# A change to a kernel

A Trainium2 kernel in raw Bass. Each change is traced through the code before it is run; then its result is given, and at the end why.

## The inputs

The reference program's inputs, by name, type and shape:

~~~text
x: float32 [6250, 128]
src: int32 [106250]
dst: int32 [106250]
edge_attr_3: float32 [106250, 3]
edge_attr_64: float32 [106250, 64]
edge_weight: float32 [106250]
L0_gnn_virt_h: float32 [1, 128]
L0_gnn_virt_edge_index: int32 [2, 1]
L0_gnn_Wq: float32 [128, 128]
L0_gnn_bq: float32 [128]
L0_gnn_Wk: float32 [128, 128]
L0_gnn_bk: float32 [128]
L0_gnn_Wv: float32 [128, 128]
L0_gnn_bv: float32 [128]
L1_gnn_W1n: float32 [128, 128]
L1_gnn_b1n: float32 [128]
L1_gnn_W2n: float32 [128, 128]
L1_gnn_b2n: float32 [128]
L1_gnn_W1e: float32 [64, 128]
L1_gnn_b1e: float32 [128]
L1_gnn_W2e: float32 [128, 128]
L1_gnn_b2e: float32 [128]
L1_gnn_gin_eps: float32 []
L1_gnn_rms_w: float32 [128]
L2_gnn_W_up0: float32 [32, 32]
L2_gnn_W_up1: float32 [32, 32]
L2_gnn_mlp_w0: float32 [8, 64]
L2_gnn_mlp_b0: float32 [64]
L2_gnn_mlp_w1: float32 [64, 64]
L2_gnn_mlp_b1: float32 [64]
L2_gnn_mlp_w2: float32 [64, 128]
L2_gnn_mlp_b2: float32 [128]
L2_gnn_W_out0: float32 [64, 32]
L2_gnn_W_out1: float32 [64, 32]
L3_gnn_W_src: float32 [128, 128]
L3_gnn_b_src: float32 [128]
L3_gnn_W_dst: float32 [128, 128]
L3_gnn_b_dst: float32 [128]
L3_gnn_W_v: float32 [128, 128]
L3_gnn_b_v: float32 [128]
~~~

## The kernel

This version passes the check below. Parts that the changes do not touch are left out, as marked.

~~~python
import itertools
from contextlib import ExitStack
import concourse.bass as bass
from concourse import mybir
P = 128
N_NODES = 6250
N_EDGES = 106250
D = 128
BLOCK = 4
STREAMS = 4
X_TILES = 12
N_TILES = -(-N_NODES // P)
GROUP = 4
N_GROUPS = -(-N_EDGES // (P * GROUP))
N_CHUNKS = GROUP * N_GROUPS
USED = -(-N_EDGES // P)
ROUND = 10
SPAN = 5
CHUNK_TILES = -(-N_CHUNKS // P)
# ... lines 20 to 25 stand in the diff
REST = N_NODES - FULL_TILES * P
HEADS0, HDIM0 = 8, 16
ED = 64
MUL, NB, RH = 32, 8, 64
SQ3 = 3.0 ** 0.5
AVG = 16.0
FAR = 1 << 20
STEP = 2.0 ** 106
LOW = -3.0e38
LN_EPS = 1e-5
RMS_EPS = 1.1920929e-07
F32 = mybir.dt.float32
I32 = mybir.dt.int32
BF16 = mybir.dt.bfloat16
ALU = mybir.AluOpType
ACT = mybir.ActivationFunctionType
AX = mybir.AxisListType
DVE_ENGINE = mybir.EngineType.DVE
PE_ENGINE = mybir.EngineType.PE
SP_ENGINE = mybir.EngineType.SP
ACT_ENGINE = mybir.EngineType.Activation
ds = bass.ds
HAND_OVER = 0.15
A_NODE = "destinations are numbers of nodes"
ZS = HEADS0 + 1
W0 = ZS + D
W2 = 2 * D
W = 2 * D
class Counter:
    def __init__(self, sem, by=1, base=0):
        self.sem, self.by, self.base, self.at, self.per, self.round = sem, by, base, 0, 0, 0
    def did(self, instruction):
        instruction.then_inc(self.sem, self.by)
        self.at += self.by
        return self, self.at
def wait(engine, *marks):
    last = {}
    for counter, at in marks:
        last[counter] = max(at, last.get(counter, 0))
    for counter, at in last.items():
        engine.wait_ge(counter.sem, counter.round * counter.per + (counter.base + at))
class Phase(ExitStack):
    def __init__(self, nc, tag, earlier):
        super().__init__()
        self.nc, self.tag, self.sems, self.earlier = nc, tag, [], earlier
    def sb(self, name, shape, dt=F32):
        return self.enter_context(self.nc.sbuf_tensor(f"{self.tag}_{name}", shape, dt))
    def sem(self, name):
        self.sems.append(self.nc.alloc_semaphore(f"{self.tag}_{name}"))
        return self.sems[-1]
    def end(self):
        self.earlier.extend(self.sems)
    def clear_earlier(self):
        self.nc.clear_and_free_semaphores(self.earlier)
        self.earlier.clear()
class Group:
    def __init__(self, i, u, per_round=ROUND):
        self.i, self.u, self.n, self.per_round = i, u, i * per_round + u, per_round
        self.r2 = u % 2
        self.old = lambda k: not isinstance(self.n, int) or self.n >= k
    def at(self, k):
        return self.u % k
    def turn(self, k):
        return self.i * (self.per_round // k) + self.u // k
    def upto(self, k):
        return self.i * self.per_round + (self.u + k + 1)
def pipeline(nc, stages, per_round=ROUND, rounds=(2, N_GROUPS // ROUND)):
    depth = max(lag for lag, _ in stages)
    assert depth <= per_round
    def step(i, v):
        for lag, fn in stages:
            g = Group(i, v - lag, per_round)
            if isinstance(g.n, int) and not 0 <= g.n < N_GROUPS:
                continue
            fn(g)
    for s in range(rounds[0] * per_round):
        step(s // per_round, s % per_round)
    with nc.Fori(*rounds, hint_back_edge=True) as i:
        for v in range(per_round):
            step(i, v)
    for s in range(rounds[1] * per_round, N_GROUPS + depth):
        step(s // per_round, s % per_round)
def build(nc, a):
    PE, V, A, G, SP = nc.tensor, nc.vector, nc.scalar, nc.gpsimd, nc.sync
# ... lines 110 to 120 left out
    fdst_t = dram("fdst_t", [ROWS, D])
    kv_t = dram("kv_t", [N_TILES * P, 2 * D])
    x1_t = dram("x1_t", [N_TILES * P, D + 1])
    up_t = dram("up_t", [N_TILES * P, D])
    fsv_t = dram("fsv_t", [N_TILES * P, 2 * D])
# ... lines 126 to 129 left out
    def sb(ctx, name, shape, dt=F32):
        return ctx.enter_context(nc.sbuf_tensor(name, shape, dt))
    x = sb(root, "x", [P, N_TILES, D])
    acc = sb(root, "acc", [P, 2, ROWS])
    xt = sb(root, "xt", [P, N_TILES, D])
# ... lines 135 to 137 left out
    inv_root_deg = sb(root, "inv_root_deg", [P, N_TILES])
    w_sdv, b_sdv = (sb(root, n, [P, 3 * D]) for n in ("w_sdv", "b_sdv"))
# ... lines 140 to 150 left out
    def summed_tiles(half, tiles):
        return acc[:, half, tiles.start * P:tiles.stop * P].rearrange("p (t d) -> p t d", d=P)
# ... lines 153 to 160 left out
    own_made, w_qkv, b_qkv = [], w_sdv, b_sdv
    def tables(ctx, closing, loaded_x, loaded_kv, loaded_b, loaded_q, made_ident, cleared_x):
        make = counters(ctx)
        pe, v, act, g = make("pe"), make("v"), make("act"), make("g")
        dma = lambda name: make(name, 16)
# ... lines 166 to 201 left out
        for to, value in ((ones_col, 1.0), (ln_eps, LN_EPS), (rms_eps, RMS_EPS)):
# ... lines 203 to 205 left out
        G.affine_select(out=ident[:], in_=ident[:], compare_op=ALU.not_equal, fill=1.0,
                        base=0, pattern=[[-1, P]], channel_multiplier=1).then_inc(made_ident, 1)
        cleared = [g.did(G.memset(to[:], 0.0)) for to in (w_up, w_out)]
        cleared.append(g.did(G.memset(acc[:], 0.0)))
        wait(V, m1, m2)
        v.did(V.tensor_copy(node_iota[:], iota_i[:]))
        v.did(V.tensor_scalar(minus_node[:], node_i[:], -1.0, None, ALU.mult))
        first = sb(ctx, "first", [P, CHUNK_TILES, 1], I32)
# ... lines 214 to 220 left out
        m = v.did(V.tensor_scalar(first[:], ints[:, :, 1:2], N_NODES, None, ALU.min))
        wait(V, m)
        m_apart = v.did(V.tensor_tensor(apart[:], ints[:, :, 1:P + 1], first[:].to_broadcast([P, CHUNK_TILES, P]),
# ... lines 224 to 228 left out
        for n, (lo, (of, to, end, ready)) in enumerate(itertools.product((0, GROUP), turned)):
# ... lines 230 to 240 left out
            copied.append(v.did(V.tensor_copy(to[:, lo * P:end], to_bank[:, 0:end - lo * P])))
# ... lines 242 to 249 left out
        for table in (q_t, fdst_t):
            d_out.did(SP.dma_start(table[N_TILES * P:ROWS, :], zeros[:]))
        yield A, 1.0
        wait(A, m_step)
        m = act.did(A.activation(reset[:], step[:], ACT.Copy, scale=STEP))
# ... lines 255 to 259 left out
    def sliced(t, k):
        return t[:, 0:k.size]
    class Stream:
        def __init__(self, ctx, number, n_streams):
            self.ctx, self.number = ctx, number
            self.pe, self.v, self.act, self.g = (Counter(ctx.sem(f"{n}{number}")) for n in ("pe", "v", "act", "g"))
            self.out = Counter(ctx.sem(f"out{number}"), 16)
            self.small = self.sb("small", [P, 5, BLOCK])
            self.stats = self.sb("stats", [P, BLOCK, 6])
            self.mean_var = self.sb("mean_var", [P, BLOCK, 2])
            self.n_banks = 2 if n_streams <= STREAMS else 1
            self.bank = [bank[self.n_banks * number + n % self.n_banks] for n in range(2)]
        def sb(self, name, shape, dt=F32):
            return self.ctx.sb(f"{name}{self.number}", shape, dt)
        def start(self, block):
            self.first = block * BLOCK
            self.size = min(BLOCK, N_TILES - self.first)
            self.own = slice(self.first, self.first + self.size)
            self.last_block = [(c, c.at) for c in (self.pe, self.v, self.act, self.g) if c.at]
            self.last_out = [(self.out, self.out.at)] if self.out.at else []
            self.entered = []
        def enter(self, engine):
            if engine not in self.entered:
                self.entered.append(engine)
                wait(engine, *self.last_block)
        def rows_are_out(self, engine):
            wait(engine, *self.last_out)
        def flat(self, n):
            return self.bank[n][:, 0:self.size * P]
        def wide(self, n):
            return self.flat(n).rearrange("p (t d) -> p t d", d=P)
        def transpose(self, of, to, n, ready=()):
            yield PE, 0.14 * self.size
            self.enter(PE)
            wait(PE, *ready)
            for j in range(self.size):
                m = PE.transpose(self.bank[n][:, j * P:(j + 1) * P], of(j), ident[:])
            m = self.pe.did(m)
            yield A, 0.6
            self.enter(A)
            wait(A, m)
            return self.act.did(A.activation(sliced(to, self), self.wide(n), ACT.Copy))
        def project(self, pairs, n, ready):
            yield PE, 0.25 * self.size * len(pairs)
            wait(PE, *ready)
            for j in range(self.size):
                for k, (xt, w) in enumerate(pairs):
                    m = PE.matmul(self.bank[n][:, j * P:(j + 1) * P], xt[:, j, :], w,
                                  start=(k == 0), stop=(k == len(pairs) - 1))
            return self.pe.did(m)
        def inverse_root(self, of, factor, eps, ready):
            col, root_of = (self.small[:, n, 0:self.size] for n in (0, 1))
            yield A, 0.25
            self.enter(A)
            wait(A, *ready)
            m = self.act.did(A.activation(root_of, of, ACT.Sqrt, bias=eps[:], scale=factor))
            yield V, 0.25
            wait(V, m)
            return self.v.did(V.reciprocal(col, root_of))
        def layernorm(self, z, to, ready):
            yield V, 0.35 * self.size
            wait(V, *ready)
            for j in range(self.size):
                m = self.v.did(V.bn_stats(self.stats[:, j, :], z[:, j, :]))
            wait(V, m)
            for j in range(self.size):
                m = self.v.did(V.bn_aggr(self.mean_var[:, j, :], self.stats[:, j, :]))
            m = yield from self.inverse_root(self.mean_var[:, 0:self.size, 1], 1.0, ln_eps, [m])
            wait(V, m)
            m = self.v.did(V.scalar_tensor_tensor(out=self.small[:, 4, 0:self.size], in0=self.mean_var[:, 0:self.size, 0],
                                                  scalar=-1.0, in1=self.small[:, 0, 0:self.size], op0=ALU.mult,
                                                  op1=ALU.mult))
            yield A, 0.4 * self.size
            self.rows_are_out(A)
            wait(A, m)
            for j in range(self.size):
                m = self.act.did(A.activation(to(j), z[:, j, :], ACT.Identity, scale=self.small[:, 0, j:j + 1],
                                              bias=self.small[:, 4, j:j + 1]))
            return m
        def project2(self, xt, ready, w, bias, to):
            done = []
            for j in range(0, self.size, 2):
                n = min(2, self.size - j)
                ps = self.bank[1 - j // 2 % 2]
                yield PE, 0.45 * n
                wait(PE, *(ready if j < 2 * self.n_banks else done[-1:]))
                for k in range(n):
                    m = PE.matmul(ps[:, k * 2 * D:(k + 1) * 2 * D], xt(j + k), w, start=True, stop=True)
                m = self.pe.did(m)
                yield V, 0.35 * n
                if j == 0:
                    self.enter(V)
                    self.rows_are_out(V)
                wait(V, m)
# ... lines 354 to 367 stand in the diff
            chains = ([also(ctx, closing)] if also else []) + [blocks(k, make(k)) for k in streams]
            upcoming = [next(chain) for chain in chains]
            chain_free, engine_free = [also_begin] * bool(also) + [begin] * n_streams, {e: 0.0 for e in ENGINES}
            while any(upcoming):
                at, _, s = min((max(chain_free[s], engine_free[step[0]]), age(s), s)
                               for s, step in enumerate(upcoming) if step)
                engine, weight = upcoming[s]
                engine_free[engine] = at + weight
                chain_free[s] = at + weight + HAND_OVER
                upcoming[s] = next(chains[s], None)
            if late:
                for e in (PE, V):
                    wait(e, *[(c, c.at) for k in streams for c in (k.pe, k.v, k.act)])
                late(ctx)
            for k in streams:
                for e in ENGINES:
                    wait(e, *[(c, c.at) for c in (k.pe, k.v, k.act, k.g, k.out) if c.at])
            for e in ENGINES:
                wait(e, *closing)
            ctx.end()
    def spread(col, width=D):
        return col.unsqueeze(2).to_broadcast([P, col.shape[1], width])
    def tiles_of(row, n):
        return row.unsqueeze(1).to_broadcast([P, n, row.shape[1]])
    def project_own(ctx, w, bias, table):
        pe, v, out = Counter(ctx.sem("pe_own")), Counter(ctx.sem("v_own")), Counter(ctx.sem("out_own"), 16)
        done = []
        for b in range(N_BLOCKS):
            own = slice(b * BLOCK, min((b + 1) * BLOCK, N_TILES))
            n = own.stop - own.start
            to = bank[b % 6][:, 0:n * P]
            if b >= 6:
                wait(PE, done[b - 6])
            for j in range(n):
                m = PE.matmul(to[:, j * P:(j + 1) * P], xt[:, own.start + j, :], w, start=True, stop=True)
            m = pe.did(m)
            wait(V, m)
            done.append(v.did(V.tensor_tensor(xt[:, own, :], to.rearrange("p (t d) -> p t d", t=n), tiles_of(bias, n), ALU.add)))
            wait(SP, done[-1])
            out.did(SP.dma_start(by_tile(table)[:, own, :], xt[:, own, :]))
        for e in (PE, V):
            wait(e, done[-1])
        return [done[-1], (out, out.at)]
    def project0():
        loaded_x = [nc.alloc_semaphore(f"loaded_x{n}") for n in range(FULL_TILES // X_TILES + 1)]
        loaded_kv, loaded_b, loaded_q, made_ident, cleared_x = (
            nc.alloc_semaphore(n) for n in ("loaded_kv", "loaded_b", "loaded_q", "made_ident", "cleared_x"))
        def make(k):
            kv = k.sb("kv", [P, BLOCK, 2 * D])
            def steps():
                yield PE, 0.1
                if k.first == 0:
                    PE.wait_ge(made_ident, 1)
                    PE.wait_ge(loaded_kv, 32)
                for n in range(k.first // X_TILES, (k.first + k.size - 1) // X_TILES + 1):
                    PE.wait_ge(loaded_x[n], 16)
                if k.first == 0:
                    yield V, 0.1
                    V.wait_ge(loaded_b, 32)
                ready = yield from k.transpose(lambda j: x[:, k.first + j, :], xt[:, k.own, :], 0)
                done = yield from k.project2(lambda j: xt[:, k.first + j, :], [ready], w_qkv[:, 0:2 * D], b_qkv[:, 0:2 * D], kv)
                yield SP, 0.4
                wait(SP, *done)
                k.out.did(SP.dma_start(by_tile(kv_t)[:, k.own, :], sliced(kv, k)))
            return steps
        def queries(ctx):
            for e in (PE, V):
                e.wait_ge(loaded_q, 32)
            own_made.append(project_own(ctx, w_qkv[:, 2 * D:], b_qkv[:, 2 * D:], q_t))
        node_phase("proj0", make, 6, lambda ctx, closing: tables(ctx, closing, loaded_x, loaded_kv, loaded_b, loaded_q, made_ident, cleared_x),
                   late=queries, also_begin=8.0)
    def after0():
        per_node, normed = [], []
        def sums_by_node(ctx, closing):
            make = counters(ctx)
            pe, v, act = make("pe_z"), make("v_z"), make("act_z")
            turned = bank[7][:, 0:N_TILES * (HEADS0 + 1)].rearrange("p (t h) -> p t h", h=HEADS0 + 1)
            zs, zi = (ctx.sb(n, [P, N_TILES, HEADS0]) for n in ("zs", "zi"))
            deg, root_of = (ctx.sb(n, [P, N_TILES]) for n in ("deg", "root_of"))
            yield PE, 4.0
            for t in range(N_TILES):
# ... lines 449 to 462 left out
            normed.append(m)
            closing.append(m)
        def make(k):
            z, t1 = k.sb("z", [P, BLOCK, D]), k.sb("t1", [P, BLOCK, D + 1])
            def by_head(t):
                return t.rearrange("p t (h c) -> p t h c", h=HEADS0)
            def steps():
                yield PE, 0.3 * k.size
                k.enter(PE)
                for j in range(k.size):
                    m = PE.transpose(k.bank[0][:, j * P:(j + 1) * P], summed_tile(0, k.first + j), ident[:])
                m = k.pe.did(m)
                yield V, 0.7
                k.enter(V)
                wait(V, m, per_node[1])
                m = k.v.did(V.tensor_tensor(by_head(sliced(z, k)), by_head(k.wide(0)),
                                            per_node[0][:, k.own, :].unsqueeze(3).to_broadcast([P, k.size, HEADS0, HDIM0]),
                                            ALU.mult))
                yield G, 1.4
                k.enter(G)
                wait(G, m)
                m = k.g.did(G.tensor_tensor(sliced(z, k), sliced(z, k), x[:, k.own, :], ALU.add))
                m = yield from k.layernorm(z, lambda j: x[:, k.first + j, :], [m])
                yield G, 1.4
                k.rows_are_out(G)
                wait(G, m)
                m = k.g.did(G.tensor_tensor(t1[:, 0:k.size, 1:], x[:, k.own, :], tiles_of(b2e[:], k.size), ALU.add))
                yield V, 0.2
                k.rows_are_out(V)
                wait(V, normed[0])
                k.v.did(V.tensor_copy(t1[:, 0:k.size, 0:1], inv_root_deg[:, k.own].unsqueeze(2)))
                yield A, 0.4 * k.size
                wait(A, m, normed[0])
                for j in range(k.size):
                    m = k.act.did(A.activation(t1[:, j, 1:], t1[:, j, 1:], ACT.Copy,
                                               scale=inv_root_deg[:, k.first + j:k.first + j + 1]))
                yield SP, 0.4
                wait(SP, m, (k.v, k.v.at))
                k.out.did(SP.dma_start(by_tile(x1_t)[:, k.own, :], sliced(t1, k)))
            return steps
        node_phase("after0", make, 7, sums_by_node)
    def after1():
        def make(k):
            h, ht, z, xb, sq = (k.sb(n, [P, BLOCK, D]) for n in ("h", "ht", "z", "xb", "sq"))
            t2 = k.sb("t2", [P, BLOCK, D])
            def steps():
                yield G, 1.4
                k.enter(G)
                mxb = k.g.did(G.tensor_tensor(sliced(xb, k), x[:, k.own, :], tiles_of(b2n[:], k.size), ALU.add))
                yield G, 1.4
                mxe = k.g.did(G.tensor_scalar(sliced(sq, k), x[:, k.own, :], eps1[:], None, ALU.mult))
                yield PE, 0.5 * k.size
                k.enter(PE)
                for j in range(k.size):
                    to = k.bank[0][:, j * P:(j + 1) * P]
                    PE.matmul(to, summed_tile(0, k.first + j), ident[:], start=True, stop=False)
                    m = PE.matmul(to, summed_tile(1, k.first + j), w2e[:], start=False, stop=True)
                m = k.pe.did(m)
                yield V, 0.2 * k.size
                k.enter(V)
                wait(V, m, mxe)
                for j in range(k.size):
                    m = k.v.did(V.scalar_tensor_tensor(out=z[:, j, :], in0=k.wide(0)[:, j, :],
                                                       scalar=inv_root_deg[:, k.first + j:k.first + j + 1],
                                                       in1=sq[:, j, :], op0=ALU.mult, op1=ALU.add))
                ready = yield from k.transpose(lambda j: z[:, j, :], ht, 0, [m])
                yield PE, 1.0
                wait(PE, ready)
                m = k.pe.did(PE.matmul(k.flat(1), w1n[:], sliced(ht, k).rearrange("p t d -> p (t d)"),
                                       start=True, stop=True))
                yield A, 0.7
                wait(A, m)
                m = k.act.did(A.activation(sliced(h, k).rearrange("p t d -> p (t d)"), k.flat(1), ACT.Relu,
                                           bias=b1n[:]))
                m = yield from k.project([(h, w2n[:])], 0, [m])
                yield V, 0.7
                wait(V, m, mxb)
                m = k.v.did(V.tensor_tensor(sliced(z, k), k.wide(0), sliced(xb, k), ALU.add))
                yield G, 1.4
                wait(G, m)
                mg = k.g.did(G.tensor_tensor(sliced(xb, k), sliced(z, k), tiles_of(rms_w[:], k.size), ALU.mult))
                yield A, 0.7
                wait(A, m)
                m = k.act.did(A.activation(sliced(sq, k), sliced(z, k), ACT.Square))
                yield V, 0.7
                wait(V, m)
                m = k.v.did(V.tensor_reduce(k.small[:, 2, 0:k.size], sliced(sq, k), AX.X, ALU.add))
                m = yield from k.inverse_root(k.small[:, 2, 0:k.size], 1.0 / D, rms_eps, [m])
                yield V, 1.2
                wait(V, m, mg)
                for j in range(k.size):
                    m = k.v.did(V.scalar_tensor_tensor(out=z[:, j, :], in0=xb[:, j, :], scalar=k.small[:, 0, j:j + 1],
                                                       in1=x[:, k.first + j, :], op0=ALU.mult, op1=ALU.add))
                m = yield from k.layernorm(z, lambda j: x[:, k.first + j, :], [m])
                ready = yield from k.transpose(lambda j: x[:, k.first + j, :], ht, 1, [m])
                m = yield from k.project([(ht, w_up[:])], 0, [ready])
                k.rows_are_out(A)
                yield A, 0.7
                wait(A, m)
                m = k.act.did(A.activation(sliced(t2, k), k.wide(0), ACT.Copy))
                yield SP, 0.4
# ... lines 564 to 570 stand in the diff
            t3 = k.sb("t3", [P, BLOCK, 2 * D])
            w_sv, b_sv = w_sdv[:, 0:2 * D], b_sdv[:, 0:2 * D]
            def steps():
                yield PE, 0.5 * k.size
                k.enter(PE)
                for j in range(k.size):
                    to = k.bank[0][:, j * P:(j + 1) * P]
                    PE.matmul(to, summed_tile(0, k.first + j), w_out[:, 0, :], start=True, stop=False)
                    m = PE.matmul(to, summed_tile(1, k.first + j), w_out[:, 1, :], start=False, stop=True)
                m = k.pe.did(m)
                yield G, 1.2
                k.enter(G)
                wait(G, m)
                k.g.did(G.memset(acc[:, :, k.own.start * P:k.own.stop * P], 0.0))
                yield V, 0.7
                k.enter(V)
                wait(V, m)
                m = k.v.did(V.tensor_tensor(sliced(z, k), k.wide(0), x[:, k.own, :], ALU.add))
                m = yield from k.layernorm(z, lambda j: x[:, k.first + j, :], [m])
                ready = yield from k.transpose(lambda j: x[:, k.first + j, :], xt[:, k.own, :], 1, [m])
                done = yield from k.project2(lambda j: xt[:, k.first + j, :], [ready], w_sv, b_sv, t3)
                yield SP, 0.4
                wait(SP, *done)
# ... lines 594 to 602 stand in the diff
            tiny = ctx.sb("tiny", [P, 1])
# ... lines 604 to 641 stand in the diff
                for j in range(k.size):
                    to = k.bank[0][:, j * P:(j + 1) * P]
                    PE.matmul(to, z[:, j, :], minus[0][:], start=True, stop=False)
                    m = PE.matmul(to, ident[:], x[:, k.first + j, :], start=False, stop=True)
                m = k.pe.did(m)
                m = yield from k.layernorm(k.wide(0), lambda j: y[:, j, :], [m])
                yield SP, 0.4
                wait(SP, m)
                whole = min(k.size, FULL_TILES - k.first)
                if whole:
                    k.out.did(SP.dma_start(a["out"][k.first * P:(k.first + whole) * P, :]
                                           .rearrange("(t p) d -> p t d", p=P), y[:, 0:whole, :]))
# ... lines 654 to 660 stand in the diff
        def __init__(self, ctx, table, width, slots=ROUND, fixed=(), sels=SPAN, own=0, cleared=False,
                     per_round=ROUND, sel=None, rows=None):
            self.ctx, self.sb, self.sem, self.table = ctx, ctx.sb, ctx.sem, table
            self.slots, self.sels, self.width, self.per_round = slots, sels, width, per_round
            self.half = per_round // 2
            self.rounds = (2 * ROUND // per_round, N_GROUPS // per_round)
            self.index_loads = self.rounds[1] - self.rounds[0] + 1
            self.from_ring = self.rounds[0] * per_round - self.half
            self.index = self.sb("index", [P, per_round * GROUP], I32)
            self.s_index = [self.sem(f"index{h}") for h in range(2)]
            self.rows = self.sb("rows", [P, slots, GROUP, width + own]) if rows is None else rows
            self.sel = self.sb("sel", [P, sels, GROUP, P]) if sel is None else sel
            self.s_rows = [self.sem(f"rows{u}") for u in range(slots)]
            self.s_sel = self.sem("sel")
            self.s_sums = [self.sem(f"sums{k}") for k in range(2)]
            self.s_added = [self.sem(f"added{i}") for i in range(GROUP)]
            self.s_load = self.sem("load")
            self.s_carry = self.sem("carry")
            self.zeroed = self.sem("zeroed")
            for to, of in fixed:
                SP.dma_start(to, of).then_inc(self.s_load, 16)
            self.loads = 16 * len(fixed)
            self.cleared = cleared
            if not cleared:
                V.memset(acc[:], 0.0).then_inc(self.zeroed, 1)
            if fixed:
                for e in (PE, V, A):
                    e.wait_ge(self.s_load, self.loads)
        def indices(self, g):
            if g.u % self.half or not g.old(self.from_ring - self.half):
                return
            if isinstance(g.n, int) and g.n + self.half >= N_GROUPS:
                return
            other = (g.u // self.half + 1) % 2
            half = self.half * GROUP
            if g.old(1):
                self.have_rows(SP, Group(g.i, g.u - 1, self.per_round))
            SP.dma_start(self.index[:, other * half:(other + 1) * half],
                         src_c[:, ds((g.n + self.half) * GROUP, half)]).then_inc(self.s_index[other], 16)
        def gather(self, g, s_free, s_ahead=None, lead=0):
            self.indices(g)
            u = g.at(self.slots)
            h = g.u // self.half % 2
            from_ring = g.old(self.from_ring)
            if g.u % self.half == 0 and from_ring:
                G.wait_ge(self.s_index[h], (g.turn(self.per_round) - self.rounds[0] + 1 + h) * 16)
            if g.old(self.slots):
                G.wait_ge(s_free, g.upto(-self.slots))
            if s_ahead is not None and g.old(lead):
                G.wait_ge(s_ahead, g.upto(-lead))
            carry(G, self.s_carry)
            for i in range(GROUP):
                at = (g.u % self.per_round) * GROUP + i
                n = edges_of(g, i)
                if not n:
                    continue
                index = self.index[0:n, at:at + 1] if from_ring else src_c[0:n, g.n * GROUP + i:g.n * GROUP + i + 1]
                G.indirect_dma_start(out=self.rows[0:n, u, i, 0:self.width], out_offset=None, in_=self.table,
                                     in_offset=bass.IndirectOffsetOnAxis(ap=index, axis=0)
                                     ).then_inc(self.s_rows[u], 16)
        def row(self, g):
            return self.rows[:, g.at(self.slots)]
        def place_of_sel(self, g):
            return self.sel[:, g.at(self.sels)]
        def have_rows(self, engine, g):
            engine.wait_ge(self.s_rows[g.at(self.slots)],
                           g.turn(self.slots) * 64 + 16 * sum(edges_of(g, i) > 0 for i in range(GROUP)))
        def summed(self, engine, g, k):
            engine.wait_ge(self.s_sums[-1], g.upto(k))
        def select(self, g, iota):
            if g.old(self.sels):
                self.summed(V, g, -self.sels)
            V.tensor_tensor(self.place_of_sel(g),
                            iota.unsqueeze(1).to_broadcast([P, GROUP, P]),
                            local[:, ds(g.n * GROUP, GROUP)].unsqueeze(2).to_broadcast([P, GROUP, P]),
                            ALU.is_equal).then_inc(self.s_sel, 1)
        def selector(self, in_place=False):
            away = None if in_place else self.sb("away", [P, GROUP, P])
            s_away = self.sem("away")
            def distance(g):
# ... lines 741 to 746 left out
                for i in range(GROUP):
                    m = A.activation(to[:, i, :], node_iota[:], ACT.Abs,
                                     bias=local[:, ds(g.n * GROUP + i, 1)], scale=-1.0)
                m.then_inc(s_away, 1)
            def at_zero(g):
# ... lines 752 to 754 left out
                A.activation(self.place_of_sel(g), self.place_of_sel(g) if in_place else away[:], ACT.Relu, bias=ones_col[:], scale=-1.0
# ... lines 756 to 807 left out
    def edges0():
        with Phase(nc, "e0", earlier) as ctx:
# ... lines 810 to 841 left out
            def turn(g):
# ... lines 843 to 850 left out
                A.activation(sel_t[:, g.r2], apart[:], ACT.Relu, bias=ones_col[:], scale=-1.0).then_inc(s_t, 1)
# ... lines 852 to 864 left out
            def products(g):
# ... lines 866 to 869 left out
                V.tensor_tensor(prod[:], ps.row(g)[:, :, 0:D], quad(B_Q[g.r2]), ALU.mult
# ... lines 871 to 877 left out
            def score(g):
# ... lines 879 to 886 left out
                A.activation(msg[:, g.at(SPAN), :, 0:HEADS0], of, ACT.Exp, scale=0.25)
                if g.old(2):
                    A.wait_ge(s_msg, g.upto(-2))
                A.activation(scores(g), of, ACT.Exp, scale=0.25).then_inc(s_score, 1)
            def scores(g):
                return bank[B_S[g.r2]][:, 0:GROUP * HEADS0].rearrange("p (i h) -> p i h", i=GROUP)
            def message(g):
                V.wait_ge(s_score, g.upto(0))
                V.tensor_tensor(msg[:, g.at(SPAN), :, ZS:].rearrange("p i (h c) -> p i h c", c=HDIM0),
                                ps.row(g)[:, :, D:2 * D].rearrange("p i (h c) -> p i h c", c=HDIM0),
                                scores(g).unsqueeze(3).to_broadcast([P, GROUP, HEADS0, HDIM0]),
                                ALU.mult).then_inc(s_msg, 1)
# ... lines 899 to 903 left out
            later = [(w_sdv[:, n * D:(n + 1) * D], a[f"W_{name}_t"]) for n, name in enumerate(("src", "v", "dst"))]
            later += [(b_sdv[:, n * D:(n + 1) * D], vec_row(a[f"L3_gnn_b_{name}"])) for n, name in enumerate(("src", "v", "dst"))]
# ... lines 906 to 910 left out
            loads += [(raw[rows, half, :], a[f"L2_gnn_W_{of}"]) for rows, half, of in (
                (slice(0, 2 * MUL), 0, "out0"), (slice(2 * MUL, P), 0, "out1"),
                (slice(0, 2 * MUL), 1, "out1"), (slice(2 * MUL, P), 1, "out1"))]
# ... lines 914 to 922 left out
            def make_weights(g):
# ... lines 924 to 926 left out
                V.tensor_scalar(w_up[:], w_up[:], MUL ** -0.5, None, ALU.mult).then_inc(s_made, 1)
                V.tensor_scalar(eps1[:], eps1[:], 1.0, None, ALU.add).then_inc(s_made, 1)
                scale = (2 * MUL) ** -0.5 / AVG
                V.tensor_scalar(w_out[0:2 * MUL, 0, 0:MUL], raw[0:2 * MUL, 0, :], scale, None, ALU.mult).then_inc(s_made, 1)
                for c, (lo, half) in enumerate(((2 * MUL, 0), (0, 1), (2 * MUL, 1))):
                    for row, factor in ((lo, scale * SQ3), (lo + MUL, scale)):
                        V.tensor_scalar(w_out[row:row + MUL, half, MUL + c:P:3], raw[row:row + MUL, half, :], factor,
                                        None, ALU.mult).then_inc(s_made, 1)
# ... lines 935 to 939 left out
    def edges1():
        with Phase(nc, "e1", earlier) as ctx:
            w1 = ctx.sb("w1", [ED + 1, D])
            ATTRS = 5
            sel = xt[:, 0:8, :].rearrange("p (s i) e -> p s i e", i=GROUP)
            attr = xt[0:ED + 1, 8:28, :].rearrange("p (s i) e -> p s i e", i=GROUP)
            floats, squares, emb = xt[:, 28:32, :], xt[:, 32:35, :], xt[:, 35:43, :]
            norm, clipped, inside = (xt[:, t, :] for t in (43, 44, 45))
            ps = EdgePass(ctx, x1_t, D + 1, own=D, sels=2, sel=sel, fixed=
# ... lines 949 to 977 left out
            def weighted(g):
                A.wait_ge(s_h, g.upto(0))
                ps.have_rows(A, g)
                for i in range(GROUP):
                    m = A.activation(ps.row(g)[:, i, D + 1:], bank[B_H[g.r2]][:, i * P:(i + 1) * P], ACT.Relu,
                                     scale=ps.row(g)[:, i, 0:1])
# ... lines 984 to 994 left out
            def radial(g):
# ... lines 996 to 1003 left out
                m = v.did(V.tensor_tensor(squares, part, part, ALU.mult))
# ... lines 1005 to 1007 left out
                mi = v.did(V.tensor_scalar(inside, length, 1.0, NB ** 0.5, ALU.is_le, ALU.mult))
# ... lines 1009 to 1011 left out
                for j in range(NB):
                    me = act.did(A.activation(emb[:, j, :], clipped, ACT.Square, scale=float(1 - NB),
                                              bias=node_iota[:, j:j + 1]))
                wait(A, me)
                me = act.did(A.activation(emb, emb, ACT.Exp, scale=-0.5))
# ... lines 1017 to 1021 left out
                m = v.did(V.tensor_tensor(squares, part, norm.unsqueeze(1).to_broadcast([P, 3, P]), ALU.mult))
# ... lines 1023 to 1027 left out
                me = v.did(V.tensor_tensor(emb, emb, inside.unsqueeze(1).to_broadcast([P, NB, P]), ALU.mult))
# ... lines 1029 to 1045 left out
    def edges2():
        with Phase(nc, "e2", earlier) as ctx:
# ... lines 1048 to 1050 left out
            u = xt[:, 48, :].rearrange("p (i k) -> p i k", i=GROUP)
            rows, sel = (xt[:, of, :].rearrange("p (s i) e -> p s i e", i=GROUP) for of in (slice(0, 32), slice(32, 48)))
# ... lines 1053 to 1055 left out
            clear = ctx.sem("clear")
# ... lines 1057 to 1108 left out
            def silu2(g):
# ... lines 1110 to 1112 left out
                for h in range(2):
                    units = slice(h * RH, (h + 1) * RH)
# ... lines 1115 to 1135 left out
            def by_direction(g):
# ... lines 1137 to 1139 left out
                V.tensor_tensor(u_c, vectors(g), direction(g), ALU.mult).then_inc(s_u_c, 1)
            def by_scalars(g):
# ... lines 1142 to 1146 left out
                V.tensor_tensor(message(g)[:, :, 0:MUL], quad(B_W[g.r2])[:, :, 0:MUL], scalars(g), ALU.mult)
                V.tensor_tensor(by_s, quad(B_W[g.r2])[:, :, MUL:2 * MUL], scalars(g), ALU.mult
# ... lines 1149 to 1156 left out
            def m1(g):
                V.wait_ge(s_by_s, g.upto(0))
                V.tensor_tensor(by_c(g)[:, :, :, 0, :], three(by_s), direction(g), ALU.mult)
            def m2(g):
                V.tensor_tensor(by_c(g)[:, :, :, 1, :], three(quad(B_W[g.r2])[:, :, 2 * MUL:3 * MUL]), vectors(g),
                                ALU.mult)
            def m3(g):
                V.wait_ge(s_u, g.upto(0))
                V.tensor_tensor(message(g)[:, :, MUL:2 * MUL], quad(B_W[g.r2])[:, :, 3 * MUL:], u, ALU.mult
# ... lines 1166 to 1173 left out
    def edges3():
        with Phase(nc, "e3", earlier) as ctx:
# ... lines 1176 to 1183 left out
            minus = ps.sb("minus", [P, P])
# ... lines 1185 to 1193 left out
            V.tensor_scalar(minus[:], ident[:], -1.0, None, ALU.mult).then_inc(start, 1)
# ... lines 1195 to 1202 left out
            def load_far(g):
# ... lines 1204 to 1208 left out
                for i in range(GROUP):
                    SP.dma_start(far[:, g.r2, i, :], fdst_t[ds(bases[i], P), :]).then_inc(s_far[g.r2], 16)
# ... lines 1211 to 1233 left out
            def leaky(g):
                V.wait_ge(s_taken, g.upto(0))
                V.scalar_tensor_tensor(out=bank[B_A[g.r2]], in0=bank[B_A[g.r2]], scalar=0.2,
                                       in1=logit[:, g.at(SPAN), :], op0=ALU.mult, op1=ALU.max).then_inc(s_l, 1)
# ... lines 1238 to 1256 left out
            def shrinks(g):
# ... lines 1258 to 1260 left out
                A.activation(rise[:], top_before(g), ACT.Relu, bias=top[:, g.at(SPAN), 0:1], scale=-1.0).then_inc(s_rise, 1)
# ... lines 1262 to 1264 left out
                A.activation(shrink[:, g.r2:g.r2 + 1], rise[:], ACT.Exp, scale=-1.0).then_inc(s_shrink, 1)
            def scaled(g):
# ... lines 1267 to 1271 left out
                A.activation(to, to, ACT.Copy, scale=shrink[:, g.r2:g.r2 + 1]).then_inc(s_scaled, 1)
            def below_top(g):
# ... lines 1274 to 1279 left out
                for i in range(GROUP):
                    m = PE.matmul(bank[B_D[g.r2]][:, i * P:(i + 1) * P], top[:, g.at(SPAN), i * P:(i + 1) * P], minus[:],
                                  start=False, stop=(i == GROUP - 1))
                m.then_inc(s_d, 1)
            def exps(g):
                A.wait_ge(s_d, g.upto(0))
                A.activation(ps.row(g)[:, :, 0:D], quad(B_D[g.r2]), ACT.Exp)
                A.activation(bank[B_D[g.r2]], bank[B_D[g.r2]], ACT.Exp).then_inc(s_exp, 1)
            def message(g):
                V.wait_ge(s_exp, g.upto(0))
                values = ps.row(g)[:, :, D:2 * D]
                V.tensor_tensor(values, values, quad(B_D[g.r2]), ALU.mult).then_inc(s_msg, 1)
# ... lines 1292 to 1300 left out
    with root:
# ... lines 1302 to 1305 left out
        after1()
# ... lines 1307 to 1309 left out
        after3()
# ... lines 1311 to 1347 left out
~~~

## The check

Each version is built for the chip and then run in the instruction-level simulator with its race detector on. The run must end, and the outputs must be finite and agree with the reference within bounds. A version can fail by a data race, a semaphore race, a deadlock, NaN or inf, wrong values, a read of memory that it has not written, or a refusal by the build. The simulator fills memory that was never written with NaN and refuses most reads of bytes that still belong to an earlier tile.

## Change 1, to the kernel above

~~~diff
--- before.py
+++ after.py
@@ -20,6 +20,7 @@
 CHUNKS_PAD = CHUNK_TILES * P
 ROWS = (N_TILES + 1) * P
 N_BLOCKS = -(-N_TILES // BLOCK)
+SHORT_FIRST = [N_BLOCKS - 1, *range(N_BLOCKS - 1)]
 LONG_ROUND = 16
 LEAD0, LEAD2 = 7, 6
 FULL_TILES = N_NODES // P
@@ -354,14 +355,14 @@
                 done.append(self.v.did(V.tensor_tensor(to[:, j:j + n, :], ps[:, 0:n * 2 * D].rearrange("p (t d) -> p t d", t=n),
                                                        tiles_of(bias, n), ALU.add)))
             return done
-    def node_phase(tag, make, n_streams=STREAMS, also=None, begin=0.0, late=None, also_begin=0.0):
+    def node_phase(tag, make, n_streams=STREAMS, also=None, begin=0.0, late=None, also_begin=0.0, order=range(N_BLOCKS)):
         with Phase(nc, tag, earlier) as ctx:
             def blocks(k, steps):
-                for b in range(k.number, N_BLOCKS, n_streams):
+                for b in order[k.number::n_streams]:
                     k.start(b)
                     yield from steps()
             def age(s):
-                return chained[s].first if chained[s] else -1
+                return order.index(chained[s].first // BLOCK) if chained[s] else -1
             streams = [Stream(ctx, s, n_streams) for s in range(n_streams)]
             chained = [None] * bool(also) + streams
             closing = []
@@ -564,7 +565,7 @@
                 wait(SP, m)
                 k.out.did(SP.dma_start(by_tile(up_t)[:, k.own, :], sliced(t2, k)))
             return steps
-        node_phase("after1", make, 6)
+        node_phase("after1", make, 6, order=SHORT_FIRST)
     def after2():
         def make(k):
             z = k.sb("z", [P, BLOCK, D])
@@ -594,9 +595,9 @@
                 k.out.did(SP.dma_start(by_tile(fsv_t)[:, k.own, :], sliced(t3, k)))
             return steps
         node_phase("after2", make, 6, late=lambda ctx: own_made.append(
-            project_own(ctx, w_sdv[:, 2 * D:], b_sdv[:, 2 * D:], fdst_t)))
+            project_own(ctx, w_sdv[:, 2 * D:], b_sdv[:, 2 * D:], fdst_t)), order=SHORT_FIRST)
     def after3():
-        inverted, minus, DIRECT = [], [], 3
+        inverted, minus, direct = {}, [], SHORT_FIRST[:4]
         def inverses(ctx, closing):
             make = counters(ctx)
             v, act = make("v_i"), make("act_i")
@@ -604,38 +605,42 @@
             m_tiny = v.did(V.memset(tiny[:], 1e-5))
             minus.append(ctx.sb("minus", [P, P]))
             minus.append(v.did(V.tensor_scalar(minus[0][:], ident[:], -1.0, None, ALU.mult)))
-            blocks = [slice(b * BLOCK, min((b + 1) * BLOCK, N_TILES)) for b in range(DIRECT, N_BLOCKS)]
+            blocks = [slice(b * BLOCK, min((b + 1) * BLOCK, N_TILES)) for b in SHORT_FIRST if b not in direct]
             yield A, 0.65 * len(blocks)
             wait(A, m_tiny)
             ready = [act.did(A.activation(xt[:, own, :], summed_tiles(0, own), ACT.Ln, bias=tiny[:])) for own in blocks]
             yield A, 0.65 * len(blocks)
             for own, m in zip(blocks, ready):
                 wait(A, m)
-                inverted.append(act.did(A.activation(xt[:, own, :], xt[:, own, :], ACT.Exp, scale=-1.0)))
+                inverted[own.start] = act.did(A.activation(xt[:, own, :], xt[:, own, :], ACT.Exp, scale=-1.0))
             closing.append(minus[1])
         def make(k):
             z, y = (k.sb(n, [P, BLOCK, D]) for n in ("z", "y"))
             def steps():
-                if k.first < DIRECT * BLOCK:
-                    yield V, 3.9
+                if k.first // BLOCK in direct:
+                    yield V, 0.97 * k.size
                     k.enter(V)
                     m = k.v.did(V.tensor_scalar(sliced(z, k), summed_tiles(0, k.own), -1.0, -1e-30, ALU.mult, ALU.add))
                     wait(V, m)
                     m = k.v.did(V.reciprocal(sliced(z, k), sliced(z, k)))
+                    yield G, 1.4
+                    k.enter(G)
+                    wait(G, m)
+                    m = k.g.did(G.tensor_tensor(sliced(z, k), sliced(z, k), summed_tiles(1, k.own), ALU.mult))
                 else:
-                    yield V, 1.5
+                    yield V, 0.7
                     k.enter(V)
-                    n = k.first // BLOCK - DIRECT
-                    wait(V, inverted[n])
+                    wait(V, inverted[k.first])
                     m = k.v.did(V.scalar_tensor_tensor(out=sliced(z, k), in0=summed_tiles(0, k.own), scalar=1e-30,
                                                        in1=xt[:, k.own, :], op0=ALU.add, op1=ALU.mult))
-                    wait(V, m)
-                    m = k.v.did(V.scalar_tensor_tensor(out=sliced(z, k), in0=sliced(z, k), scalar=2.0, in1=xt[:, k.own, :],
+                    yield G, 1.4
+                    k.enter(G)
+                    wait(G, inverted[k.first])
+                    mg = k.g.did(G.tensor_tensor(sliced(y, k), xt[:, k.own, :], summed_tiles(1, k.own), ALU.mult))
+                    yield V, 0.7
+                    wait(V, m, mg)
+                    m = k.v.did(V.scalar_tensor_tensor(out=sliced(z, k), in0=sliced(z, k), scalar=2.0, in1=sliced(y, k),
                                                        op0=ALU.subtract, op1=ALU.mult))
-                yield G, 1.4
-                k.enter(G)
-                wait(G, m)
-                m = k.g.did(G.tensor_tensor(sliced(z, k), sliced(z, k), summed_tiles(1, k.own), ALU.mult))
                 yield PE, 0.5 * k.size
                 k.enter(PE)
                 wait(PE, m, minus[1])
@@ -654,7 +659,7 @@
                 if whole < k.size:
                     k.out.did(SP.dma_start(a["out"][FULL_TILES * P:N_NODES, :], y[0:REST, whole, :]))
             return steps
-        node_phase("after3", make, 6, inverses)
+        node_phase("after3", make, 6, inverses, order=SHORT_FIRST)
     def edges_of(g, i):
         return P if not isinstance(g.n, int) else min(P, max(0, N_EDGES - (g.n * GROUP + i) * P))
     class EdgePass:
~~~

### Trace

1. The hunks, in order.
 - Hunk 1 adds `SHORT_FIRST`. With N_TILES = 49 and BLOCK = 4, N_BLOCKS = 13, so the list is [12, 0, 1, ..., 11].
 - Hunk 2 gives `node_phase` an `order` argument, used by the slice `order[k.number::n_streams]` and by `age`.
 - Hunk 3 passes that order to after1 (x, acc, `t2`, `up_t`).
 - Hunk 4 passes it to after2 (acc, xt, `t3`, `fsv_t`), makes `inverted` a dict, and sets `direct = SHORT_FIRST[:4]` = [12, 0, 1, 2].
 - Hunk 5 rewrites after3. The inverses now cover blocks 3 to 11. The Vector chain is split. GpSimd now writes `z` on the direct path and `y` on the other path.
 - Hunk 6 passes the order to after3.

2. Hunks 1 and 2. The default `range(N_BLOCKS)` supports both slicing and `.index`, so the unchanged phases keep their block lists. With six streams the lists become: stream 0 has [12, 5, 11], stream 1 [0, 6], stream 2 [1, 7], stream 3 [2, 8], stream 4 [3, 9], stream 5 [4, 10]. All 13 blocks appear once. Is `first` set before `age` reads it? `upcoming = [next(chain) for chain in chains]` runs `k.start(b)` for every stream first. Closed.

3. after1 with the short block first. Block 12 has first = 48 and size = 1. Could a full block afterwards meet columns that were never written? Each block writes through `sliced(...)` or `range(k.size)` with its own size and reads the same extent, and `flat(n)` is `size * P` columns. Stream 0 then takes block 5 with size 4 and writes all four tiles before reading them. `t2` is guarded by `k.rows_are_out(A)` before the ScalarE copy that writes it, and the buffers of the earlier block by `enter`. The order changes nothing here.

4. after2 with the short block first. In `project2`, size 1 takes only j = 0, whose PE wait is `ready`, and V does `self.enter(V)` and `self.rows_are_out(V)` before writing `t3`. `late` emits waits on PE and V for every stream's pe, v and act counters, so `project_own` does not depend on which block came last. Closed.

5. after3, build time. Streams 4 and 5 start with blocks 3 and 4, which read `inverted[12]` and `inverted[16]`. Could the key be missing when that line is traced? The list scheduler by hand:
 - At 0, the inverses chain has age -1 and is taken. A is busy to 5.85, and the chain is free at 6.0.
 - At 0, stream 0 takes V for 0.97. At 0.97, stream 1 takes V for 3.88, to 4.85.
 - Stream 0 does G at 1.12 and PE at 2.67. Its layernorm takes V at 4.85, to 5.2.
 - Stream 1 does G at 5.0. Stream 2 (block 1) beats streams 4 and 5 by age and takes V from 5.2 to 9.08.
 - Stream 0 takes A at 5.85, to 6.1. The inverses chain takes A at 6.1, and all nine Exp marks are stored.

 V is next free at 9.08, so the first `wait(V, inverted[k.first])` is traced after the dict is filled. The keys `own.start` are 12, 16, ..., 44, and `k.first` takes the same values. No KeyError.

6. Deadlock. Every mark comes from an instruction emitted before its wait, in one linear emission order. A holds the nine Ln, then the Sqrt of stream 0, then the Exps. The Sqrt waits on V, PE and G work of block 12, none of which waits for an Exp. No cycle.

7. Arithmetic of the split path. Formerly z = (acc0 + 1e-30)·xt, then (z - 2)·xt, then times acc1. Now y = xt·acc1 and z = (z - 2)·y, the same product regrouped. `mg` and `m` are both awaited before the second V operation. The new GpSimd operands xt, acc half 1 and `y` are all SBUF, so the Trainium skill's bar on GpSimd touching PSUM is not met. The Exp that makes xt is awaited on G by `wait(G, inverted[k.first])`. Values close.

8. The direct path. V writes the negative reciprocal into `z`, and G waits m and multiplies in place. Block 12 was formerly inverted through xt and now uses `reciprocal` on one tile. `enter(V)` guards `z` against the PE reads of the stream's earlier block. Closed.

9. The new writer of `y`. Who else touches `y`? Three accesses are printed: ScalarE writes it in `k.layernorm(k.wide(0), lambda j: y[:, j, :], [m])`, the output DMA reads it (`y[:, 0:whole, :]` or `y[0:REST, whole, :]`), and now `mg = k.g.did(G.tensor_tensor(sliced(y, k), xt[:, k.own, :], summed_tiles(1, k.own), ALU.mult))` writes it.
 The ScalarE write is preceded by `self.rows_are_out(A)`, which waits on the stream's `out` counter. Does the G write have a similar wait? Its lines are `k.enter(G)` and `wait(G, inverted[k.first])`. `enter` waits `last_block`, built as `for c in (self.pe, self.v, self.act, self.g)`; `out` is absent and lives in `last_out`.

10. Stream 1 by hand. Block 0 ends with four ScalarE writes of `y`; then SP waits for the last and starts the DMA of `y[:, 0:4, :]`, with out to reach 16. Block 6 is non-direct. Its G enters by waiting for block 0's pe, v, act and g totals. The act total is the very mark that releases the DMA, so SP and G are released by the same event. G then needs `inverted[24]`, unrelated to the DMA. G rewrites `y[:, 0:4, :]` while the DMA may still be reading it.

11. Could another path supply the order? V's operations in block 6 before the G write wait only for `last_block` and `inverted[24]`. The only wait on this stream's `out` in block 6 is `rows_are_out(A)` inside layernorm, which follows the G write through V and PE. Other streams wait on their own `out` counters. The Trainium skill puts most of a DMA's roughly 2 µs fixed cost in completion, and makes the full semaphore count the sign that it is done; no such wait precedes this write.

12. The same gap elsewhere. Stream 0 goes from block 12 (DMA reads `y[0:106, 0, :]`) to block 5, then from 5 to 11. Streams 2 to 5 reach blocks 7 to 10. Each second block is non-direct, so every stream meets it. In the old code G wrote only `z`, which no DMA reads, so the gap is new.

13. Weighing. Ordering, dict keys, short-block extents, arithmetic and operand legality close. The unordered pair is the read of `y` by an output DMA and the next block's GpSimd write of `y`. It occurs in all six streams, and no semaphore separates the two on any schedule. Overwritten rows of `out` would be a consequence, but the race detector should report the pair first. Forecast: a data race on `y` in after3.

Verdict before the run: it fails with a data race (chance of passing: 4 in 100).

### Result

The version failed with a data race.

~~~text
RaceCondition: Single-core race (core 0)
WRITE(after3_y0) without proper synchronization with prior op READ(after3_y0) that updates after3_out0 to 16, but this WRITE only waited on after3_out0 >= 0 since its last clear or decrement (2336 increments before that are not counted). The prior op is SDMA packets on HWDGE queue of SP (qSPDynamicHW) engines 0,1 (#3208 on engine 0).
Prior Instruction I-25313 :  SP DMACopy wait:S[after3_act0]>=2 out=[dt.float32@out_x_set+786432:[[128, 106], [1, 128]]] in=[dt.float32@after3_y0_set:[[512, 106], [1, 128]]] queue=qSPDynamicHW mode=Copy oob_is_err=True cce_op=AluOpType.bypass single_packet=False ant_dge_precooked=True  update:S[after3_out0]+=16
Current Instruction I-25389 :  PL TensorTensor wait:S[after3_act_i]>=12 out=[dt.float32@after3_y0_set:[[512, 128], [1, 512]]] in=[dt.float32@xt_set+2560:[[6272, 128], [1, 512]], dt.float32@acc_set+8960:[[12800, 128], [1, 512]]] op=AluOpType.mult  update:S[after3_g0]++1
~~~

## Trying a fix

Steps 9 to 12 found this fault. The message names stream 0: I-25313 is block 12's store, reading `after3_y0` on 106 partitions and raising `after3_out0` to 16; I-25389 is block 5's GpSimd multiply, held by `after3_act_i` at 12 but by no count of `after3_out0`.

~~~diff
--- before.py
+++ after.py
@@ -636,4 +636,5 @@
                     yield G, 1.4
                     k.enter(G)
+                    k.rows_are_out(G)
                     wait(G, inverted[k.first])
                     mg = k.g.did(G.tensor_tensor(sliced(y, k), xt[:, k.own, :], summed_tiles(1, k.own), ALU.mult))
~~~

`k.rows_are_out(G)` holds GpSimd until all of the stream's earlier stores have raised `out`, so the read of `y` ends before the new write. For a first block the list is empty. The stores depend only on earlier blocks, so no cycle arises. ScalarE's later write of `y` follows V's read through PE and layernorm. The remaining risk is a second fault hidden behind this one, such as an unordered use elsewhere in the new order. Chance of passing: 90 in 100.

The patched version passed the check.

The run confirms that with `k.rows_are_out(G)` the check finds no race on `y`; the patched version was not run on a chip. The patch cures the fault and keeps all of change 1. It gives up the overlap of this GpSimd multiply, and of the GpSimd work queued behind it, with the stream's earlier store of `y`. That one line serves every non-direct block in all six streams, and the printed code shows no other place to mend.

## Why change 1 failed

The deciding rule is that the source of a DMA is free for a compute engine's write only once that engine knows the DMA complete, as after a wait for the DMA's full semaphore increment, by that engine or by one whose later work it waits for. It rests on the message and on the Trainium skill's page on DMA, where only the full 16 means completion. Before the change GpSimd wrote only `z`, and ScalarE's write of `y` had `rows_are_out(A)` before it. A chip could therefore send overwritten rows (not run).

The trace in hindsight. Steps 9 to 12 decided it: step 9 notes that `last_block` lacks `out`, and step 12 names stream 0 going from block 12 to block 5, the reported pair.

Step 8 is false in "`enter(V)` guards `z` against the PE reads of the stream's earlier block". The direct blocks 12, 0, 1 and 2 are the first blocks of streams 0 to 3, so `last_block` is empty and that call waits for nothing; no earlier block exists to guard against.

Step 9 is false in "Three accesses are printed": the new second Vector operation also reads `y`, as `in1=sliced(y, k)`. That read is ordered, by `wait(V, m, mg)` before it and by the v mark in the next block's `enter(G)` after it, so the forecast is not affected.

The patched version, which differs by one wait, supports steps 2 to 7, which found no fault in the reordering, the dict or the regrouped product.

To carry over. When a change makes another engine write a buffer that an output DMA reads, check that a wait for the DMA's full completion count is ordered before its write, either on this engine or on one whose later work it waits for. A wait on compute counters that were all raised without waiting for the DMA does not cover it.
